# Reordering the delta stage's prologue across the tensor, scalar and vector engines, and moving the zero fill of the MoE slot buffers into the attention stage

A Trainium2 kernel in raw Bass, reviewed for correctness before it was run.

## The reference

~~~python
import numpy as np
import jax
import jax.numpy as jnp
def _softmax(x, axis=-1):
    return jax.nn.softmax(x, axis=axis)
def _gelu(x):
    return jax.nn.gelu(x, approximate=True)
def _silu(x):
    return jax.nn.silu(x)
def _sigmoid(x):
    return jax.nn.sigmoid(x)
def _layernorm(x, axis=-1, eps=1e-05):
    m = jnp.mean(x, axis=axis, keepdims=True)
    v = jnp.var(x, axis=axis, keepdims=True)
    return (x - m) / jnp.sqrt(v + eps)
def _scatter_add(tgt, idx, src, axis=0):
    return tgt.at[idx].add(src)
def _segment_sum(src, seg, n):
    return jax.ops.segment_sum(src, seg, n)
kernel_name = 'mk_hybrid_d1_jaxref_r8_1d3fa1'
def setup_inputs(seed: int=0):
    np.random.seed(seed)
    _w = jnp.asarray
    def _L0_attn_a_setup():
        import jax, jax.numpy as jnp
        import numpy as np
        import math
        B, T, H = (2, 256, 256)
        NH = 16
        HS = H // NH
        ROPE_BASE = 10000.0
        def apply_rope(x):
            hs = x.shape[-1]
            t = jnp.arange(x.shape[2], dtype=jnp.float32)
            inv_freq = 1.0 / ROPE_BASE ** (jnp.arange(0, hs, 2, dtype=jnp.float32) / hs)
            ang = t[:, None] * inv_freq[None, :]
            cos, sin = (jnp.cos(ang), jnp.sin(ang))
            x1, x2 = (x[..., 0::2], x[..., 1::2])
            out_even = x1 * cos - x2 * sin
            out_odd = x1 * sin + x2 * cos
            return jnp.stack([out_even, out_odd], axis=-1).reshape(x.shape)
        key = jax.random.key(seed)
        ks = jax.random.split(key, 9)
        s = 1.0 / math.sqrt(H)
        inp = {'x': jax.random.normal(ks[0], (B, T, H), dtype=jnp.float32)}
        for i, name in enumerate(['q', 'k', 'v', 'o']):
            inp[f'W{name}'] = jax.random.normal(ks[1 + i], (H, H), dtype=jnp.float32) * s
            inp[f'b{name}'] = jax.random.normal(ks[5 + i], (H,), dtype=jnp.float32) * 0.01
        return inp
    _L0_attn_a_in = _L0_attn_a_setup()
    def _L0_attn_b_setup():
        import jax, jax.numpy as jnp
        import numpy as np
        from jax import lax
        B, S, HID = (4, 256, 256)
        NH, DK, DV = (32, 64, 64)
        KDIM, VDIM = (NH * DK, NH * DV)
        CONV_DIM = 2 * KDIM + VDIM
        K_CONV = 4
        EPS = 1e-06
        def _l2norm(x):
            return x * lax.rsqrt(jnp.sum(x * x, -1, keepdims=True) + EPS)
        key = jax.random.key(seed)
        ks = jax.random.split(key, 8)
        return {'hidden_states': jax.random.normal(ks[0], (B, S, HID), jnp.float32), 'w_qkvz': jax.random.normal(ks[1], (2 * KDIM + 2 * VDIM, HID), jnp.float32) * 0.02, 'w_ba': jax.random.normal(ks[2], (2 * NH, HID), jnp.float32) * 0.02, 'conv_w': jax.random.normal(ks[3], (CONV_DIM, 1, K_CONV), jnp.float32) * 0.5, 'A_log': jnp.log(jax.random.uniform(ks[4], (NH,), jnp.float32, 0.1, 16.0)), 'dt_bias': jnp.ones((NH,), jnp.float32), 'norm_weight': jnp.ones((DV,), jnp.float32), 'w_out': jax.random.normal(ks[5], (HID, VDIM), jnp.float32) * 0.02}
    _L0_attn_b_in = _L0_attn_b_setup()
    def _L0_ffn_setup():
        import jax, jax.numpy as jnp
        import numpy as np
        H = 256
        I = 176
        E = 16
        K = 2
        N_SHARED = 2
        IS = I * N_SHARED
        ROUTED_SCALE = 1.0
        CAPACITY = 128
        def _moe_forward(hidden_states, gate_w, w_gate, w_up, w_down, ws_gate, ws_up, ws_down):
            B, S, _ = hidden_states.shape
            x = hidden_states.reshape(-1, H)
            T = x.shape[0]
            logits = jnp.einsum('th,eh->te', x.astype(jnp.float32), gate_w.astype(jnp.float32))
            scores = jax.nn.softmax(logits, axis=-1)
            topk_w, topk_idx = jax.lax.top_k(scores, K)
            topk_w = (topk_w * ROUTED_SCALE).astype(x.dtype)
            flat_idx = topk_idx.reshape(-1)
            order = jnp.argsort(flat_idx)
            sorted_e = flat_idx[order]
            sorted_t = order // K
            counts = jnp.bincount(flat_idx, length=E)
            starts = jnp.cumsum(counts) - counts
            pos = jnp.arange(T * K) - starts[sorted_e]
            buf = jnp.zeros((E, CAPACITY, H), x.dtype).at[sorted_e, pos].set(x[sorted_t], mode='drop')
            g = jax.nn.silu(jnp.einsum('ech,ehi->eci', buf, w_gate))
            u = jnp.einsum('ech,ehi->eci', buf, w_up)
            expert_out = jnp.einsum('eci,eih->ech', g * u, w_down)
            gathered = expert_out[sorted_e, pos]
            out_flat = jnp.zeros((T * K, H), x.dtype).at[order].set(gathered)
            y = (out_flat.reshape(T, K, H) * topk_w[..., None]).sum(axis=1)
            sh = jnp.einsum('ti,ih->th', jax.nn.silu(x @ ws_gate) * (x @ ws_up), ws_down)
            return (y + sh).reshape(B, S, H)
        key = jax.random.key(seed)
        ks = jax.random.split(key, 8)
        B, S = (2, 128)
        scale = 0.02
        return {'hidden_states': jax.random.normal(ks[0], (B, S, H), jnp.float32), 'gate_w': jax.random.normal(ks[1], (E, H), jnp.float32) * scale, 'w_gate': jax.random.normal(ks[2], (E, H, I), jnp.float32) * scale, 'w_up': jax.random.normal(ks[3], (E, H, I), jnp.float32) * scale, 'w_down': jax.random.normal(ks[4], (E, I, H), jnp.float32) * scale, 'ws_gate': jax.random.normal(ks[5], (H, IS), jnp.float32) * scale, 'ws_up': jax.random.normal(ks[6], (H, IS), jnp.float32) * scale, 'ws_down': jax.random.normal(ks[7], (IS, H), jnp.float32) * scale}
    _L0_ffn_in = _L0_ffn_setup()
    _d = {'L0_attn_a_x': _L0_attn_a_in['x'], 'L0_attn_a_Wq': _L0_attn_a_in['Wq'], 'L0_attn_a_bq': _L0_attn_a_in['bq'], 'L0_attn_a_Wk': _L0_attn_a_in['Wk'], 'L0_attn_a_bk': _L0_attn_a_in['bk'], 'L0_attn_a_Wv': _L0_attn_a_in['Wv'], 'L0_attn_a_bv': _L0_attn_a_in['bv'], 'L0_attn_a_Wo': _L0_attn_a_in['Wo'], 'L0_attn_a_bo': _L0_attn_a_in['bo'], 'L0_attn_b_w_qkvz': _L0_attn_b_in['w_qkvz'], 'L0_attn_b_w_ba': _L0_attn_b_in['w_ba'], 'L0_attn_b_conv_w': _L0_attn_b_in['conv_w'], 'L0_attn_b_A_log': _L0_attn_b_in['A_log'], 'L0_attn_b_dt_bias': _L0_attn_b_in['dt_bias'], 'L0_attn_b_norm_weight': _L0_attn_b_in['norm_weight'], 'L0_attn_b_w_out': _L0_attn_b_in['w_out'], 'L0_ffn_gate_w': _L0_ffn_in['gate_w'], 'L0_ffn_w_gate': _L0_ffn_in['w_gate'], 'L0_ffn_w_up': _L0_ffn_in['w_up'], 'L0_ffn_w_down': _L0_ffn_in['w_down'], 'L0_ffn_ws_gate': _L0_ffn_in['ws_gate'], 'L0_ffn_ws_up': _L0_ffn_in['ws_up'], 'L0_ffn_ws_down': _L0_ffn_in['ws_down']}
    _x0 = _d['L0_attn_a_x']
    _d['L0_attn_a_x'] = jax.random.normal(jax.random.fold_in(jax.random.key(seed), 1), (4, 256, 256), dtype=_x0.dtype)
    del _x0
    return _d
def reference(L0_attn_a_x, L0_attn_a_Wq, L0_attn_a_bq, L0_attn_a_Wk, L0_attn_a_bk, L0_attn_a_Wv, L0_attn_a_bv, L0_attn_a_Wo, L0_attn_a_bo, L0_attn_b_w_qkvz, L0_attn_b_w_ba, L0_attn_b_conv_w, L0_attn_b_A_log, L0_attn_b_dt_bias, L0_attn_b_norm_weight, L0_attn_b_w_out, L0_ffn_gate_w, L0_ffn_w_gate, L0_ffn_w_up, L0_ffn_w_down, L0_ffn_ws_gate, L0_ffn_ws_up, L0_ffn_ws_down):
    def _L0_attn_a_ref(x, Wq, bq, Wk, bk, Wv, bv, Wo, bo):
        import jax, jax.numpy as jnp
        import numpy as np
        import math
        B, T, H = (2, 256, 256)
        NH = 16
        HS = H // NH
        ROPE_BASE = 10000.0
        def apply_rope(x):
            hs = x.shape[-1]
            t = jnp.arange(x.shape[2], dtype=jnp.float32)
            inv_freq = 1.0 / ROPE_BASE ** (jnp.arange(0, hs, 2, dtype=jnp.float32) / hs)
            ang = t[:, None] * inv_freq[None, :]
            cos, sin = (jnp.cos(ang), jnp.sin(ang))
            x1, x2 = (x[..., 0::2], x[..., 1::2])
            out_even = x1 * cos - x2 * sin
            out_odd = x1 * sin + x2 * cos
            return jnp.stack([out_even, out_odd], axis=-1).reshape(x.shape)
        Bsz, Tl, h = x.shape
        q = (x @ Wq + bq).reshape(Bsz, Tl, NH, HS).transpose(0, 2, 1, 3)
        k = (x @ Wk + bk).reshape(Bsz, Tl, NH, HS).transpose(0, 2, 1, 3)
        v = (x @ Wv + bv).reshape(Bsz, Tl, NH, HS).transpose(0, 2, 1, 3)
        q = apply_rope(q)
        k = apply_rope(k)
        scale = 1.0 / math.sqrt(HS)
        attn = jnp.einsum('bhqd,bhkd->bhqk', q, k) * scale
        attn = jax.nn.softmax(attn, axis=-1)
        tril = jnp.tril(jnp.ones((Tl, Tl), dtype=attn.dtype))
        attn = attn * tril[None, None, :, :]
        out = jnp.einsum('bhqk,bhkd->bhqd', attn, v)
        o = out.transpose(0, 2, 1, 3).reshape(Bsz, Tl, h)
        return o @ Wo + bo
    def _L0_attn_b_ref(hidden_states, w_qkvz, w_ba, conv_w, A_log, dt_bias, norm_weight, w_out):
        import jax, jax.numpy as jnp
        import numpy as np
        from jax import lax
        B, S, HID = (4, 256, 256)
        NH, DK, DV = (32, 64, 64)
        KDIM, VDIM = (NH * DK, NH * DV)
        CONV_DIM = 2 * KDIM + VDIM
        K_CONV = 4
        EPS = 1e-06
        def _l2norm(x):
            return x * lax.rsqrt(jnp.sum(x * x, -1, keepdims=True) + EPS)
        Bsz, Sl, _ = hidden_states.shape
        qkvz = (hidden_states @ w_qkvz.T).reshape(Bsz, Sl, NH, 2 * DK + 2 * DV)
        q, k, v, z = jnp.split(qkvz, [DK, 2 * DK, 2 * DK + DV], axis=-1)
        ba = (hidden_states @ w_ba.T).reshape(Bsz, Sl, NH, 2)
        b, a = (ba[..., 0], ba[..., 1])
        mixed = jnp.concatenate([q.reshape(Bsz, Sl, -1), k.reshape(Bsz, Sl, -1), v.reshape(Bsz, Sl, -1)], -1)
        mixed = jnp.swapaxes(mixed, 1, 2)
        mixed = lax.conv_general_dilated(mixed, conv_w, (1,), [(K_CONV - 1, 0)], dimension_numbers=('NCH', 'OIH', 'NCH'), feature_group_count=CONV_DIM)
        mixed = jnp.swapaxes(mixed, 1, 2)
        qf, kf, vf = jnp.split(mixed, [KDIM, 2 * KDIM], axis=-1)
        q = qf.reshape(Bsz, Sl, NH, DK)
        k = kf.reshape(Bsz, Sl, NH, DK)
        v = vf.reshape(Bsz, Sl, NH, DV)
        g = -jnp.exp(A_log) * jax.nn.softplus(a + dt_bias)
        beta = jax.nn.sigmoid(b)
        q = _l2norm(q) * DK ** (-0.5)
        k = _l2norm(k)
        qs = jnp.moveaxis(q, 1, 0)
        ks_ = jnp.moveaxis(k, 1, 0)
        vs = jnp.moveaxis(v, 1, 0)
        gs = jnp.moveaxis(g, 1, 0)
        bs = jnp.moveaxis(beta, 1, 0)
        def step(Sstate, xs):
            q_t, k_t, v_t, g_t, b_t = xs
            Sstate = Sstate * jnp.exp(g_t)[..., None, None]
            kv = jnp.einsum('bhk,bhkv->bhv', k_t, Sstate)
            delta = (v_t - kv) * b_t[..., None]
            Sstate = Sstate + k_t[..., :, None] * delta[..., None, :]
            o_t = jnp.einsum('bhk,bhkv->bhv', q_t, Sstate)
            return (Sstate, o_t)
        S0 = jnp.zeros((Bsz, NH, DK, DV), q.dtype)
        _, o = lax.scan(step, S0, (qs, ks_, vs, gs, bs))
        o = jnp.moveaxis(o, 0, 1)
        var = jnp.mean(o * o, -1, keepdims=True)
        o = o * lax.rsqrt(var + EPS) * norm_weight * jax.nn.sigmoid(z)
        return o.reshape(Bsz, Sl, VDIM) @ w_out.T
    def _L0_ffn_ref(hidden_states, gate_w, w_gate, w_up, w_down, ws_gate, ws_up, ws_down):
        import jax, jax.numpy as jnp
        import numpy as np
        H = 256
        I = 176
        E = 16
        K = 2
        N_SHARED = 2
        IS = I * N_SHARED
        ROUTED_SCALE = 1.0
        CAPACITY = 128
        def _moe_forward(hidden_states, gate_w, w_gate, w_up, w_down, ws_gate, ws_up, ws_down):
            B, S, _ = hidden_states.shape
            x = hidden_states.reshape(-1, H)
            T = x.shape[0]
            logits = jnp.einsum('th,eh->te', x.astype(jnp.float32), gate_w.astype(jnp.float32))
            scores = jax.nn.softmax(logits, axis=-1)
            topk_w, topk_idx = jax.lax.top_k(scores, K)
            topk_w = (topk_w * ROUTED_SCALE).astype(x.dtype)
            flat_idx = topk_idx.reshape(-1)
            order = jnp.argsort(flat_idx)
            sorted_e = flat_idx[order]
            sorted_t = order // K
            counts = jnp.bincount(flat_idx, length=E)
            starts = jnp.cumsum(counts) - counts
            pos = jnp.arange(T * K) - starts[sorted_e]
            buf = jnp.zeros((E, CAPACITY, H), x.dtype).at[sorted_e, pos].set(x[sorted_t], mode='drop')
            g = jax.nn.silu(jnp.einsum('ech,ehi->eci', buf, w_gate))
            u = jnp.einsum('ech,ehi->eci', buf, w_up)
            expert_out = jnp.einsum('eci,eih->ech', g * u, w_down)
            gathered = expert_out[sorted_e, pos]
            out_flat = jnp.zeros((T * K, H), x.dtype).at[order].set(gathered)
            y = (out_flat.reshape(T, K, H) * topk_w[..., None]).sum(axis=1)
            sh = jnp.einsum('ti,ih->th', jax.nn.silu(x @ ws_gate) * (x @ ws_up), ws_down)
            return (y + sh).reshape(B, S, H)
        return _moe_forward(hidden_states, gate_w, w_gate, w_up, w_down, ws_gate, ws_up, ws_down)
    x = L0_attn_a_x
    x = x + _L0_attn_a_ref(_layernorm(x, axis=-1), L0_attn_a_Wq, L0_attn_a_bq, L0_attn_a_Wk, L0_attn_a_bk, L0_attn_a_Wv, L0_attn_a_bv, L0_attn_a_Wo, L0_attn_a_bo)
    x = x + _L0_ffn_ref(_layernorm(x, axis=-1), L0_ffn_gate_w, L0_ffn_w_gate, L0_ffn_w_up, L0_ffn_w_down, L0_ffn_ws_gate, L0_ffn_ws_up, L0_ffn_ws_down)
    x = x + _L0_attn_b_ref(_layernorm(x, axis=-1), L0_attn_b_w_qkvz, L0_attn_b_w_ba, L0_attn_b_conv_w, L0_attn_b_A_log, L0_attn_b_dt_bias, L0_attn_b_norm_weight, L0_attn_b_w_out)
    x = x + _L0_ffn_ref(_layernorm(x, axis=-1), L0_ffn_gate_w, L0_ffn_w_gate, L0_ffn_w_up, L0_ffn_w_down, L0_ffn_ws_gate, L0_ffn_ws_up, L0_ffn_ws_down)
    return x
_drawn_inputs = setup_inputs
def setup_inputs(seed=0):
    import zlib
    import numpy as np
    out = dict(_drawn_inputs(seed))
    spreads = {'L0_attn_b_dt_bias': (1.0, 0.6), 'L0_attn_b_norm_weight': (1.0, 0.2)}
    factors = {'L0_attn_a_bq': 8.0,
     'L0_attn_a_bk': 8.0,
     'L0_attn_a_bv': 7.673,
     'L0_attn_a_bo': 4.838,
     'L0_ffn_gate_w': 8.0,
     'L0_ffn_w_gate': 8.0,
     'L0_ffn_w_up': 8.0,
     'L0_ffn_w_down': 8.0}
    for name, (base, spread) in spreads.items():
        noise = np.random.default_rng([zlib.crc32(name.encode()), seed]).standard_normal(out[name].shape)
        drawn = base * np.exp(spread * noise) if base else spread * noise
        out[name] = jnp.asarray(drawn.astype(out[name].dtype))
    for name, factor in factors.items():
        out[name] = (out[name] * factor).astype(out[name].dtype)
    return out
~~~

## The kernel before

This version passed the check below.

Parts that the change does not touch are left out, as marked.

~~~python
import numpy as np
import concourse.bass as bass
from concourse import mybir
from contextlib import ExitStack, contextmanager
F32 = mybir.dt.float32
BF16 = mybir.dt.bfloat16
U32 = mybir.dt.uint32
ALU = mybir.AluOpType
ACT = mybir.ActivationFunctionType
AX = mybir.AxisListType
P = 128
B, T, H = 4, 256, 256
NT = B * T // P
KC = H // P
LN_EPS = 1e-5
NHA, HSA = 16, 16
HPT = P // HSA
VPITCH = P + HSA
E, I, CAP = 16, 176, 128
IS = 2 * I
IH = I // 2
SHC = [(0, 128), (128, 128), (256, 96)]
NH, D = 32, 64
NP = NH // 2
TAPS = 4
PADT = T + TAPS - 1
GEPS = 1e-6
# ... lines 28 to 32 left out
@contextmanager
def semaphores(nc):
    taken = []
    def take(name):
        taken.append(nc.alloc_semaphore(name=name))
        return taken[-1]
    yield take
    nc.all_engine_barrier()
    nc.clear_and_free_semaphores(taken)
    nc.all_engine_barrier()
def stage_load(k, I_):
    nc = k.nc
    with semaphores(nc) as take, nc.Block() as block:
        loaded = take("common_loaded")
        @block.sync
        def _(sp):
            xs = I_["x"].rearrange("b (h p) d -> p (b h) d", p=P)
            sp.dma_start(k.X[:, :, :], xs).then_inc(loaded, 16)
            for dst, src in ((k.ident, "ident"), (k.tri_incl, "tri_incl"), (k.tri_strict, "tri_strict")):
                sp.dma_start(dst[:, :], I_[src]).then_inc(loaded, 16)
            for bufs in k.bufs:
                sp.dma_start(bufs.rearrange("(p r) d -> p (r d)", p=P), I_["zeros"]).then_inc(loaded, 16)
            sp.wait_ge(loaded, 4 * 16 + 16 * len(k.bufs))
        @block.gpsimd
        def _(pool):
            pool.memset(k.eps[:, :], LN_EPS)
def stage_attention_a(k, I_):
    nc, X, ident, PS = k.nc, k.X, k.ident, k.PS
    NS = NHA
    with semaphores(nc) as take, ExitStack() as ctx:
        def sb(name, shape, dt=F32):
            return ctx.enter_context(nc.sbuf_tensor(name, shape, dt))
        def sem(name):
            return take(name)
        w_qkv = sb("a_w_qkv", [P, KC, 3 * H])
        b_qkv = sb("a_b_qkv", [P, 3 * H])
        w_o = sb("a_w_o", [P, KC, H])
        b_o = sb("a_b_o", [P, H])
        cos = sb("a_cos", [P, 2, 2, HSA])
        sin = sb("a_sin", [P, 2, 2, HSA])
        head_rows = sb("a_head_rows", [P, HPT])
        stats = sb("a_stats", [P, NT, 6])
        mv = sb("a_mv", [P, NT, 2])
        std = sb("a_std", [P, NT])
        rstd = sb("a_rstd", [P, NT])
        xn = sb("a_xn", [P, 2, H])
        xT = sb("a_xT", [P, KC, T])
        qk = sb("a_qk", [P, 2, 2 * H])
        qk_cos = sb("a_qk_cos", [P, 2, 2 * H])
        qk_sin = sb("a_qk_sin", [P, 2, 2 * H])
        qT = sb("a_qT", [P, 2, 2, T])
        kT = sb("a_kT", [P, 2, 2, HPT, T])
        v_pad = sb("a_v_pad", [P, 2, 2, 2, HPT * VPITCH])
        neg_max = sb("a_neg_max", [P, 4, 2])
        row_sum = sb("a_row_sum", [P, 4, 2])
        row_inv = sb("a_row_inv", [P, 4, 2])
        probs = sb("a_probs", [P, 3, 2, T])
        probsT = sb("a_probsT", [P, 2, 2, 2, T])
        oT = sb("a_oT", [P, 2, T])
        y = sb("a_y", [P, 2, H])
        loaded = sem("a_loaded")
        v_zero = sem("a_v_zero")
        stats_done = sem("a_stats_done")
        mv_done = sem("a_mv_done")
        std_done = sem("a_std_done")
        rstd_done = sem("a_rstd_done")
        xn_done = sem("a_xn_done")
        xT_in_psum = sem("a_xT_in_psum")
        xT_done = sem("a_xT_done")
        qkv_in_psum = sem("a_qkv_in_psum")
        qk_done = sem("a_qk_done")
        rope_parts = sem("a_rope_parts")
        rope_done = sem("a_rope_done")
        qkT_in_psum = sem("a_qkT_in_psum")
        qT_done = sem("a_qT_done")
        kT_done = sem("a_kT_done")
        scores_done = sem("a_scores_done")
        max_done = sem("a_max_done")
        exp_done = sem("a_exp_done")
        inv_done = sem("a_inv_done")
        probs_done = sem("a_probs_done")
        probsT_in_psum = sem("a_probsT_in_psum")
# ... lines 115 to 118 left out
        y_in_psum = sem("a_y_in_psum")
        y_done = sem("a_y_done")
        x_done = sem("a_x_done")
        SC = [PS[:, j, :].rearrange("p (h t) -> p h t", h=2) for j in range(3)]
        TR = [PS[:, 3 + j, :].rearrange("p (h c t) -> p h c t", h=2, c=2) for j in range(2)]
        OT = [PS[:, 5, 0:T], PS[:, 6, 0:T]]
        BANK = PS[:, 7, :]
        QKT = BANK.rearrange("p (u n t) -> p u n t", u=2, n=2)
        YB = BANK.rearrange("p (n d) -> p n d", n=2)
        def first(i):
            return isinstance(i, int) and i == 0
        with nc.Block() as block:
            @block.sync
            def _(sp):
                for dst, name in ((w_qkv, "a_w_qkv"), (w_o, "a_w_o"), (cos, "a_cos"), (sin, "a_sin"),
                                  (head_rows, "a_head_rows")):
                    sp.dma_start(dst[tuple(slice(None) for _ in dst.shape)], I_[name]).then_inc(loaded, 16)
                sp.dma_start(b_qkv[:, :], I_["a_b_qkv"].partition_broadcast(P)).then_inc(loaded, 16)
                sp.dma_start(b_o[:, :], I_["a_b_o"].partition_broadcast(P)).then_inc(loaded, 16)
                sp.wait_ge(loaded, 7 * 16)
            @block.gpsimd
            def _(pool):
                pool.memset(v_pad[:, :, :, :, :], 0.0).then_inc(v_zero, 1)
            @block.tensor
            def _(pe):
                pe.wait_ge(loaded, 7 * 16)
                def scores(i, par, s):
                    hp, qt = s // 2, s % 2
                    if s == 0:
                        pe.wait_ge(qT_done, i + 1)
                        pe.wait_ge(kT_done, i * 2 + 2)
                        if not first(i):
                            pe.wait_ge(exp_done, i * 2 * NS)
                    if s >= 3:
                        pe.wait_ge(exp_done, i * 2 * NS + 2 * (s - 2))
                    u, r = hp // 4, 2 * hp % HPT
                    pe.matmul(SC[s % 3], qT[:, par, u, qt * P:(qt + 1) * P], kT[:, par, u, r:r + 2, :],
                              start=True, stop=True).then_inc(scores_done, 1)
                def turn_probs(i, s):
                    qt = s % 2
                    pe.wait_ge(probs_done, i * 2 * NS + 2 * (s + 1))
                    if s == 0 and not first(i):
                        pe.wait_ge(diag_done, i * NS)
                        pe.wait_ge(full_done, i * (NS // 2))
# ... lines 163 to 183 left out
                def turn_input(i):
                    pe.wait_ge(xn_done, i * 2 + 2)
                    if not first(i) and not first(i - 1):
                        pe.wait_ge(y_done, i - 1)
                    for n in range(2):
# ... lines 189 to 226 left out
                def batch(i, par, ahead=True):
                    scores(i, par, 0)
                    for s in range(NS + 4):
# ... lines 230 to 235 left out
                        if ahead:
# ... lines 237 to 246 left out
                            if s == 16:
                                turn_qk(i + 1, 1)
                        if s == 1 and not first(i):
                            project_out(i - 1)
                turn_input(0)
# ... lines 252 to 263 left out
            def _(act):
                def exps(i, s):
                    act.wait_ge(max_done, i * NS + s + 1)
                    if s == 0 and not first(i):
                        act.wait_ge(probsT_in_psum, i * NS)
                    if s >= 3:
# ... lines 270 to 274 left out
                def full_block(i, hp):
                    act.wait_ge(diag_done, i * NS + 2 * hp + 2)
                    if hp >= 2 or not first(i):
                        act.wait_ge(av_done, i * (NS // 2) + hp - 1)
                    nc.scalar.copy(probsT[:, hp % 2, :, 0, P:T], TR[1][:, :, 0, :]).then_inc(full_done, 1)
# ... lines 280 to 287 left out
                def batch(i, par, ahead=True):
                    for s in range(NS + 2):
# ... lines 290 to 293 left out
                        if s == 11:
                            act.wait_ge(av_done, i * (NS // 2) + 4)
                            if not first(i):
                                act.wait_ge(y_in_psum, i)
                            nc.scalar.copy(oT[:, 0, :], OT[0]).then_inc(oT_done, 1)
# ... lines 299 to 312 left out
            def _(dve):
                dve.wait_ge(loaded, 7 * 16)
                dve.wait_ge(v_zero, 1)
                def row_max(i, s):
# ... lines 317 to 327 left out
                def diag_block(i, s):
                    hp, qt = s // 2, s % 2
                    dve.wait_ge(probsT_in_psum, i * NS + s + 1)
                    if qt == 0 and (hp >= 2 or not first(i)):
                        dve.wait_ge(av_done, i * (NS // 2) + hp - 1)
                    nc.vector.tensor_tensor(probsT[:, hp % 2, :, qt, qt * P:(qt + 1) * P],
# ... lines 334 to 343 left out
                def layer_norm(i):
                    if not first(i):
                        dve.wait_ge(xT_in_psum, i)
                    for n in range(2):
# ... lines 348 to 392 left out
                def batch(i, par, ahead=True):
                    for s in range(NS + 2):
# ... lines 395 to 400 left out
                        if ahead:
# ... lines 402 to 411 left out
                            if s == 17:
                                spread_k(i + 1, 1 - par)
                        if s == 2 and not first(i):
                            add_out(i - 1)
                layer_norm(0)
# ... lines 417 to 429 left out
def stage_moe(k, I_, run, bufs, outs):
    nc, X, ident, PS = k.nc, k.X, k.ident, k.PS
    EG = 4
    with semaphores(nc) as take, ExitStack() as ctx:
        def sb(name, shape, dt=F32):
            return ctx.enter_context(nc.sbuf_tensor(f"m{run}_{name}", shape, dt))
# ... lines 436 to 441 left out
        w_su = sb("w_su", [P, KC, IS])
        w_sd = sb("w_sd", [P, len(SHC), H])
        w_gu = sb("w_gu", [P, EG, KC * 2 * I])
        w_d = sb("w_d", [IH, EG, 2 * H])
# ... lines 446 to 453 left out
        def load_experts(sp, g, up_done, down_done):
            for j in range(EG):
                if up_done is not None:
                    sp.wait_ge(up_done, g * EG - EG + j + 1)
                sp.dma_start(w_gu[:, j:j + 1, :], I_["m_w_gu"].rearrange("e p n -> p e n")[:, bass.ds(g * EG + j, 1), :])\
                    .then_inc(gu_loaded[j], 16)
                if down_done is not None:
                    sp.wait_ge(down_done, g * EG - EG + j + 1)
                sp.dma_start(w_d[:, j:j + 1, :], I_["m_w_d"].rearrange("e p n -> p e n")[:, bass.ds(g * EG + j, 1), :])\
                    .then_inc(d_loaded[j], 16)
        TH = NT * P // 2
        NCH = len(SHC)
        UP = [(PS[:, 0, :], PS[:, 1, :]), (PS[:, 2, :], PS[:, 3, :])]
# ... lines 467 to 509 left out
        with ExitStack() as c1:
            def sb1(name, shape, dt=F32):
                return c1.enter_context(nc.sbuf_tensor(f"m{run}_{name}", shape, dt))
# ... lines 513 to 550 left out
            LG = PS[:, 4, 0:NT * E].rearrange("p (n e) -> p n e", e=E)
            RK = PS[:, 5, 0:NT * E].rearrange("p (n e) -> p n e", e=E)
# ... lines 553 to 660 left out
        with ExitStack() as c2:
            def sb2(name, shape, dt=F32):
                return c2.enter_context(nc.sbuf_tensor(f"m{run}_{name}", shape, dt))
# ... lines 664 to 682 left out
            with nc.Block() as block:
                @block.gpsimd
                def _(pool):
                    for q in range(2):
                        for n in range(NT):
                            pool.indirect_dma_start(
                                out=bufs[:, :], out_offset=bass.IndirectOffsetOnAxis(ap=slot_in[:, q, n:n + 1], axis=0),
                                in_=xn[:, n, :], in_offset=None, bounds_check=E * CAP - 1,
                                oob_is_err=False).then_inc(scattered, 16)
                    pool.wait_ge(scattered, 16 * 2 * NT)
                @block.sync
                def _(sp):
                    def load_rows(g, j):
                        sp.dma_start(rows[:, j, :], bufs[bass.ds((g * EG + j) * CAP, CAP), :])\
                            .then_inc(rows_loaded[j], 16)
                    def store(g, j):
# ... lines 699 to 781 left out
        with ExitStack() as c3:
            got = c3.enter_context(nc.sbuf_tensor(f"m{run}_got", [P, NT, 2, H], F32))
# ... lines 784 to 822 left out
LEVELS = [2, 4, 8, 16, 32]
NG = 4
WPAIR = KC * 4 * P + 3 * TAPS
def stage_delta(k, I_):
    nc, X, ident, PS = k.nc, k.X, k.ident, k.PS
    NL = len(LEVELS)
    with semaphores(nc) as take, ExitStack() as ctx:
        def sb(name, shape, dt=F32):
            return ctx.enter_context(nc.sbuf_tensor("d_" + name, shape, dt))
# ... lines 832 to 854 left out
        with ExitStack() as c1:
            def sb1(name, shape, dt=F32):
                return c1.enter_context(nc.sbuf_tensor("d_" + name, shape, dt))
# ... lines 858 to 886 left out
            BA = PS[:, 4, :].rearrange("p (n c) -> p n c", n=NT)
# ... lines 888 to 994 left out
        LT = sb("LT", [P, NG, B, P])
        AT = sb("AT", [P, NG, B, P])
        TT = sb("TT", [P, NG, B, P])
        TN = sb("TN", [P, NG, B, P])
# ... lines 999 to 1012 left out
        proj_done = sem("proj_done")
        pad_done = sem("pad_done")
        z_in_psum = sem("z_in_psum")
        z_tanh_done = sem("z_tanh_done")
        w_gated_done = sem("w_gated_done")
        conv_step = [sem(f"conv_step{j}") for j in range(3)]
# ... lines 1019 to 1026 left out
        qkT_in_psum = sem("qkT_in_psum")
        qkT_done = sem("qkT_done")
        g_tri_done = sem("g_tri_done")
        decay_in_psum = sem("decay_in_psum")
# ... lines 1031 to 1033 left out
        LT_done = sem("LT_done")
        AT_done = sem("AT_done")
        picked_done = sem("picked_done")
        pairs_done = sem("pairs_done")
# ... lines 1038 to 1068 left out
        G = [four(4 + q) for q in range(NG)]
        LOW, HIGH = slice(0, D), slice(D, P)
        with nc.Block() as block:
# ... lines 1072 to 1087 left out
                sp.dma_start(w_out[:, :].unsqueeze(1), wo_src(NP - 1)).then_inc(wo_loaded, 16)
            @block.tensor
            def _(pe):
                def pairs_to(n):
                    return min(n, NP) if isinstance(n, int) else n
                def project(p, par, m):
                    j, half = m // 2, m % 2
                    if m == 0:
                        pe.wait_ge(w_loaded[par], (p - par) * 8 + 16)
                    if m < 4:
                        after_qkT(p, m)
                    else:
                        pe.wait_ge(pad_done, p * 6 + m - 3)
                    for c in range(KC):
                        w0 = (c * 4 + j) * P
                        last = pe.matmul(PS[:, m % 4, :], w_pair[:, par, w0:w0 + P],
                                         xT[:, c, half * 512:(half + 1) * 512],
                                         start=(c == 0), stop=(c == KC - 1))
                    last.then_inc(proj_done, 1)
                def after_qkT(p, m):
                    if not (isinstance(p, int) and p == 0):
                        pe.wait_ge(qkT_done, (p - 1) * 4 + [3, 4, 1, 2][m])
                def project_z(p, par, m):
                    for n in range(4 * m, 4 * m + 4):
                        for c in range(KC):
                            w0 = (c * 4 + 3) * P
                            if n == 4 * m and c == 0:
                                pe.wait_ge(pad_done, pairs_to(p + 2) * 6)
                            last = pe.matmul(PS[:, 2 + m, n % 4 * P:(n % 4 + 1) * P],
                                             xT[:, c, n * P:(n + 1) * P], w_pair[:, par, w0:w0 + P],
                                             start=(c == 0), stop=(c == KC - 1))
                    last.then_inc(z_in_psum, 1)
                def to_tokens(p, m):
                    j, half = m // 2, m % 2
                    pe.wait_ge(conv_step[j], (p + 1) * TAPS)
                    if m < 4:
                        if isinstance(p, int) and p == 0:
                            pe.wait_ge(pad_done, 6)
                        elif isinstance(p, int) and p == 1:
                            pe.wait_ge(AT_done, 2 * NG)
                        else:
                            pe.wait_ge(x_done, (p - 2) * 4 + m + 1)
                    else:
                        pe.wait_ge(qk_tok_done, p * 4 + m - 3)
                    flat = conv[:, j, :, :].rearrange("p b t -> p (b t)")
                    for n in range(4):
                        t0 = (4 * half + n) * P
                        last = pe.transpose(PS[:, m % 4, n * P:(n + 1) * P], flat[:, t0:t0 + P], ident[:, :])
                    last.then_inc(tok_in_psum, 1)
                def to_channels(p, m):
                    pe.wait_ge(qk_tok_done, p * 4 + [3, 4, 4, 4][m])
                    if m >= 2:
                        pe.wait_ge(v_tok_done, p * 2 + m - 1)
                    for n in range(4):
                        last = pe.transpose(PS[:, (m + 2) % 4, n * P:(n + 1) * P],
                                            qk_tok[:, m // 2, 4 * (m % 2) + n, :], ident[:, :])
                    last.then_inc(qkT_in_psum, 1)
                def decays(p, q):
                    pe.wait_ge(g_tri_done, p * NG + q + 1)
                    if q == 0:
                        pe.wait_ge(pad_done, pairs_to(p + 2) * 6)
                        pe.wait_ge(z_tanh_done, p * 2 + 2)
                    pe.matmul(PS[:, q, :], after[:, :], g_tri[:, q, :, :].rearrange("p b t -> p (b t)"),
                              start=True, stop=True).then_inc(decay_in_psum, 1)
                def products_of(p, par, m):
                    q, pairb = m // 2, m % 2
                    hd, ch = q // 2, q % 2
                    if m < 4:
                        pe.wait_ge(decay_done, p * NG + m + 1)
                        if m == 0:
                            pe.wait_ge(qkT_done, p * 4 + 4)
                    else:
                        pe.wait_ge(AT_done, p * 2 * NG + m - 3)
                    for e in range(2):
                        n = 2 * (2 * pairb + e) + ch
                        rows = qkT[hd * D:(hd + 1) * D, par, n, :, :]
                        last = pe.matmul(PS[:, m % 4, e * 2 * P:(e + 1) * 2 * P], rows[:, 0, :],
                                         rows.rearrange("p a t -> p (a t)"), start=True, stop=True)
                    last.then_inc(kk_in_psum, 1)
                def turn(p, lv, q):
# ... lines 1168 to 1230 left out
                def recur(p, par, ahead2, ahead):
# ... lines 1232 to 1278 left out
                    if ahead:
                        for m in range(2):
                            project_z(p + 1, 1 - par, m)
                        for q in range(NG):
                            decays(p + 1, q)
                    for hd in range(2):
                        pe.wait_ge(u_done, p * NG + 2 + hd + 1)
                        out_rows(2 * hd + 1)
                def turn_out(p, m):
                    if m == 0:
                        pe.wait_ge(AT_done, pairs_to(p + 2) * 2 * NG)
                    pe.wait_ge(o_out_done, p * 2 + m + 1)
                    for n in range(4 * m, 4 * m + 4):
                        last = pe.transpose(PS[:, m, n % 4 * P:(n % 4 + 1) * P], o_out[:, n, :], ident[:, :])
                    last.then_inc(oT_in_psum, 1)
                def project_out(p, m):
                    if m == 0:
                        pe.wait_ge(w_gated_done, p + 1)
                        pe.wait_ge(oT_done, p * 2 + 2)
                    for n in (2 * m, 2 * m + 1):
                        last = pe.matmul(PS[:, m, n % 2 * H:(n % 2 + 1) * H], oT[:, n * P:(n + 1) * P],
                                         w_gated[:, :], start=True, stop=True)
                    last.then_inc(y_in_psum, 1)
                def products(p, par):
                    for m in range(2 * NG):
                        products_of(p, par, m)
                def pair(p, par, ahead2=True, ahead=True, behind=True):
                    invert(p, par, ahead, behind)
                    recur(p, par, ahead2, ahead)
                    if ahead:
                        products(p + 1, 1 - par)
                for m in range(6):
                    project(0, 0, m)
                for m in range(6):
                    to_tokens(0, m)
                for m in range(4):
                    to_channels(0, m)
                for m in range(6):
                    project(1, 1, m)
                for m in range(2):
                    project_z(0, 0, m)
                for q in range(NG):
                    decays(0, q)
                products(0, 0)
                pair(0, 0, behind=False)
                with pe.Fori(0, NP // 2 - 2) as i:
                    pair(2 * i + 1, 1)
                    pair(2 * i + 2, 0)
                pair(NP - 3, 1)
                pair(NP - 2, 0, ahead2=False)
                pair(NP - 1, 1, ahead2=False, ahead=False)
                for m in range(2):
                    turn_out(NP - 1, m)
                for m in range(4):
                    project_out(NP - 1, m)
            @block.scalar
            def _(act):
                def copy_projected(p, m):
                    j, half = m // 2, m % 2
                    if m % 2 == 0 and not (isinstance(p, int) and p == 0):
                        act.wait_ge(conv_step[j], p * TAPS)
                    act.wait_ge(proj_done, p * 6 + m + 1)
                    nc.scalar.copy(pad[:, j, 2 * half:2 * half + 2, TAPS - 1:PADT],
                                   PS[:, m % 4, :].rearrange("p (b t) -> p b t", b=2)).then_inc(pad_done, 1)
                def tanh_z(p, par, m):
                    act.wait_ge(z_in_psum, p * 2 + m + 1)
                    nc.scalar.activation(z_tanh[:, par, 4 * m:4 * m + 4, :], four(2 + m), ACT.Tanh, scale=0.5)\
                        .then_inc(z_tanh_done, 1)
                def square_of(p, m):
                    act.wait_ge(tok_in_psum, p * 6 + m + 1)
                    if not (isinstance(p, int) and p == 0 and m < 2):
                        act.wait_ge(ssum_done, p * 4 + m - 1)
                    nc.scalar.activation(square[:, m % 2], four(m), ACT.Square,
# ... lines 1352 to 1355 left out
                def copy_qkT(p, par, m):
                    act.wait_ge(qkT_in_psum, p * 4 + m + 1)
                    nc.scalar.copy(qkT[:, par, 4 * (m % 2):4 * (m % 2) + 4, 1 - m // 2, :], four((m + 2) % 4))\
                        .then_inc(qkT_done, 1)
                def first_tap(p, par, j):
                    w0 = KC * 4 * P + j * TAPS + TAPS - 1
                    if not (isinstance(p, int) and p == 0):
                        act.wait_ge(tok_in_psum, (p - 1) * 6 + 2 * j + 2)
                    act.wait_ge(pad_done, p * 6 + 2 * j + 2)
                    nc.scalar.activation(conv[:, j], pad[:, j, :, TAPS - 1:TAPS - 1 + T], ACT.Copy,
                                         scale=w_pair[:, par, w0:w0 + 1]).then_inc(conv_step[j], 1)
                def exp_decay(p, q):
                    act.wait_ge(decay_in_psum, p * NG + q + 1)
                    nc.scalar.activation(decay[:, q], four(q), ACT.Exp).then_inc(decay_done, 1)
# ... lines 1370 to 1389 left out
                def recur(p, par, ahead2, ahead):
                    def run_ahead(m):
                        if ahead2:
                            copy_projected(p + 2, m)
                    for hd in range(2):
                        copy_first(p, 2 * hd, hd)
# ... lines 1396 to 1408 left out
                        run_ahead(m)
                    act.wait_ge(wo_loaded, p * 16 + 16)
                    nc.scalar.activation(w_gated[:, :], w_out[:, :], ACT.Copy, scale=gate_w[:, 0:1])\
                        .then_inc(w_gated_done, 1)
                    if ahead:
                        for m in range(2):
                            tanh_z(p + 1, 1 - par, m)
                        for q in range(NG):
                            exp_decay(p + 1, q)
                    act.wait_ge(o_tok_done, p * NG + NG)
                    nc.scalar.activation(o_square[:, :, :], o_tok[:, :, :], ACT.Square,
                                         scale=float(D) ** -0.5).then_inc(o_square_done, 1)
                def copy_oT(p):
                    for m in range(2):
                        act.wait_ge(oT_in_psum, p * 2 + m + 1)
                        nc.scalar.copy(oT[:, 512 * m:512 * (m + 1)], PS[:, m, :]).then_inc(oT_done, 1)
                def pair(p, par, ahead2=True, ahead=True, behind=True):
                    invert(p, par, ahead, behind)
                    recur(p, par, ahead2, ahead)
                act.wait_ge(pads_zero, 1)
                for m in range(6):
                    copy_projected(0, m)
                for j in range(3):
                    first_tap(0, 0, j)
                for m in range(4):
                    square_of(0, m)
                for m in range(2):
                    copy_v(0, 0, m)
                for m in range(4):
                    copy_qkT(0, 0, m)
                for m in range(6):
                    copy_projected(1, m)
                for m in range(2):
                    tanh_z(0, 0, m)
                for q in range(NG):
                    exp_decay(0, q)
                pair(0, 0, behind=False)
                with act.Fori(0, NP // 2 - 2) as i:
                    pair(2 * i + 1, 1)
                    pair(2 * i + 2, 0)
                pair(NP - 3, 1)
                pair(NP - 2, 0, ahead2=False)
                pair(NP - 1, 1, ahead2=False, ahead=False)
                copy_oT(NP - 1)
            @block.vector
            def _(dve):
                def conv_tap(p, par, j, step):
                    tap = TAPS - 1 - step
                    w0 = KC * 4 * P + j * TAPS + tap
                    dve.wait_ge(conv_step[j], p * TAPS + step)
                    nc.vector.scalar_tensor_tensor(
                        out=conv[:, j], in0=pad[:, j, :, tap:tap + T], scalar=w_pair[:, par, w0:w0 + 1],
                        in1=conv[:, j], op0=ALU.mult, op1=ALU.add).then_inc(conv_step[j], 1)
                def lengths(p, m):
                    dve.wait_ge(square_done, p * 4 + m + 1)
                    nc.vector.tensor_reduce(ssum[:, m, :], square[:, m % 2].rearrange("p n (h d) -> p (n h) d", h=2),
                                            AX.X, ALU.add).then_inc(ssum_done, 1)
                def unit(p, m):
                    dve.wait_ge(rnorm_done, p * 4 + m + 1)
                    nc.vector.tensor_tensor(
# ... lines 1469 to 1483 left out
                def weigh_qk(p, m):
# ... lines 1485 to 1487 left out
                    nc.vector.tensor_tensor(AT[:, q, 2 * pairb:2 * pairb + 2, :], prod[:, :, 1, :],
                                            decay_incl[:, q, 2 * pairb:2 * pairb + 2, :], ALU.mult)\
                        .then_inc(AT_done, 1)
                def pick_pairs(p, q):
                    dve.wait_ge(LT_done, (p * NG + q) * B + B)
                    nc.vector.tensor_tensor(TT[:, q], LT[:, q], bc(pair_mask[:, :], 1, B), ALU.mult)\
                        .then_inc(picked_done, 1)
                def sum_out(p):
                    dve.wait_ge(o_square_done, p + 1)
                    nc.vector.tensor_reduce(o_sum[:, :], o_square[:, :, :].rearrange("p n (h d) -> p (n h) d", h=2),
                                            AX.X, ALU.add).then_inc(o_sum_done, 1)
                def products(p):
                    for q in range(NG):
                        weigh_kk(p, 2 * q)
# ... lines 1502 to 1504 left out
                        weigh_qk(p, 2 * q + 1)
                        if q == 1 and not (isinstance(p, int) and p == 0):
                            sum_out(p - 1)
                def invert(p, par, ahead, behind):
                    for lv in range(NL):
                        for q in range(NG):
# ... lines 1511 to 1517 left out
                            if ahead and lv == 3 and q in (0, 2):
                                unit(p + 1, q // 2)
                            if ahead and lv == 4 and q < 2:
                                unit(p + 1, 2 + q)
                        for q in range(NG):
                            dve.wait_ge(delta_in_psum, (p * NL + lv) * NG + q + 1)
# ... lines 1524 to 1526 left out
                        if ahead and lv in (2, 3):
                            for m in range(2):
                                lengths(p + 1, 2 * (lv - 2) + m)
                def by_head(t, p, hd, ch):
                    return bc(t[:, bass.ds(2 * p + hd, 1), ch:NT:2].rearrange("p o n -> p (o n)"), 2, D)
# ... lines 1532 to 1567 left out
                    for m in range(2):
                        nc.vector.scalar_tensor_tensor(out=o_out[:, 4 * m:4 * m + 4, :],
                                                       in0=z_tanh[:, par, 4 * m:4 * m + 4, :], scalar=1.0,
                                                       in1=o_out[:, 4 * m:4 * m + 4, :], op0=ALU.add,
                                                       op1=ALU.mult).then_inc(o_out_done, 1)
                def add_out(p, m):
                    dve.wait_ge(y_in_psum, p * 4 + m + 1)
                    xs = X[:, 2 * m:2 * m + 2, :]
                    nc.vector.tensor_tensor(xs, xs, PS[:, m, :].rearrange("p (n d) -> p n d", n=2), ALU.add)\
                        .then_inc(x_done, 1)
                def pair(p, par, ahead=True, behind=True):
                    invert(p, par, ahead, behind)
                    recur(p, par)
                    if ahead:
                        products(p + 1)
                    else:
                        sum_out(p)
                for j in range(3):
                    for step in range(1, TAPS):
                        conv_tap(0, 0, j, step)
                for m in range(4):
                    lengths(0, m)
                    unit(0, m)
                products(0)
                pair(0, 0, behind=False)
                with dve.Fori(0, NP // 2 - 2) as i:
                    pair(2 * i + 1, 1)
                    pair(2 * i + 2, 0)
                pair(NP - 3, 1)
                pair(NP - 2, 0)
                pair(NP - 1, 1, ahead=False)
                gate_out(NP - 1, 1)
                for m in range(4):
                    add_out(NP - 1, m)
            @block.gpsimd
            def _(pool):
                def make_g_tri(p, q):
                    hd, ch = q // 2, q % 2
                    if not (isinstance(p, int) and p == 0):
                        pool.wait_ge(decay_in_psum, (p - 1) * NG + q + 1)
                    col = g[:, bass.ds(2 * p + hd, 1), ch:NT:2].rearrange("p o n -> p (o n)")
                    pool.tensor_tensor(g_tri[:, q], bc(k.tri_incl[:, :], 1, B), bc(col, 2, P), ALU.mult)\
                        .then_inc(g_tri_done, 1)
# ... lines 1611 to 1673 left out
def build(nc, I_, out):
    k = Core()
    k.nc = nc
    k.bufs = [nc.dram_tensor(f"slot_rows{run}", [E * CAP, H], F32).ap() for run in range(2)]
    results = [nc.dram_tensor(f"slot_results{run}", [E * CAP, H], F32).ap() for run in range(2)]
    with ExitStack() as ctx:
        def sb(name, shape):
            return ctx.enter_context(nc.sbuf_tensor(name, shape, F32))
# ... lines 1682 to 1686 left out
        k.PS = ctx.enter_context(nc.psum_tensor("psum", [P, 8, 512], F32))
        stage_load(k, I_)
        stage_attention_a(k, I_)
        stage_moe(k, I_, 0, k.bufs[0], results[0])
        stage_delta(k, I_)
        stage_moe(k, I_, 1, k.bufs[1], results[1])
        with semaphores(nc) as take, nc.Block() as block:
            stored = take("stored_out")
# ... lines 1695 to 1698 left out
def host_constants():
# ... lines 1700 to 1715 left out
    out["m_expert_no"] = np.tile(np.arange(E, dtype=f), (P, 1))
    out["zeros"] = np.zeros((P, E * CAP * H // P), f)
    out["after"] = np.ascontiguousarray(np.tril(np.ones((P, P), f), -1))
    i, j = np.arange(P)[:, None], np.arange(P)[None, :]
# ... lines 1720 to 1723 left out
def lay_out(x):
# ... lines 1725 to 1737 left out
    gu = np.concatenate([g[m + "w_gate"], g[m + "w_up"]], 2)
    down = np.zeros((len(SHC) * P, H), np.float32)
    down[:IS] = g[m + "ws_down"]
    out.update({
# ... lines 1742 to 1745 left out
        "m_w_su": c(g[m + "ws_up"].reshape(KC, P, IS).transpose(1, 0, 2)),
        "m_w_sd": c(down.reshape(len(SHC), P, H).transpose(1, 0, 2)),
    })
    d = "L0_attn_b_"
# ... lines 1750 to 1761 left out
def kernel(**inputs):
# ... lines 1763 to 1766 left out
    I_ = {n: nc.dram_tensor("in_" + n, a.shape, mybir.dt.from_np(a.dtype), kind="ExternalInput").ap()
          for n, a in arrays.items()}
    out = nc.dram_tensor("out_x", [B, T, H], F32, kind="ExternalOutput").ap()
# ... lines 1770 to 1773 left out
~~~

## The change

The zero fill of the two DRAM slot buffers leaves the load stage and runs on the sync queue behind attention, where nothing else needs that queue. In the delta stage, pair 0's decays and products now come before pair 1's projections, so the vector engine can reach the first inversion sooner. The first convolution tap is issued as soon as its two projections are copied, and the row-length reductions run one step ahead of the normalisations. The PSUM bank waits of pairs 0 and 1 are rewritten for the new order.

~~~diff
--- before.py
+++ after.py
@@ -49,11 +49,9 @@
             xs = I_["x"].rearrange("b (h p) d -> p (b h) d", p=P)
             sp.dma_start(k.X[:, :, :], xs).then_inc(loaded, 16)
             for dst, src in ((k.ident, "ident"), (k.tri_incl, "tri_incl"), (k.tri_strict, "tri_strict")):
                 sp.dma_start(dst[:, :], I_[src]).then_inc(loaded, 16)
-            for bufs in k.bufs:
-                sp.dma_start(bufs.rearrange("(p r) d -> p (r d)", p=P), I_["zeros"]).then_inc(loaded, 16)
-            sp.wait_ge(loaded, 4 * 16 + 16 * len(k.bufs))
+            sp.wait_ge(loaded, 4 * 16)
         @block.gpsimd
         def _(pool):
             pool.memset(k.eps[:, :], LN_EPS)
 def stage_attention_a(k, I_):
@@ -90,8 +88,9 @@
         probsT = sb("a_probsT", [P, 2, 2, 2, T])
         oT = sb("a_oT", [P, 2, T])
         y = sb("a_y", [P, 2, H])
         loaded = sem("a_loaded")
+        slots_zero = sem("a_slots_zero")
         v_zero = sem("a_v_zero")
         stats_done = sem("a_stats_done")
         mv_done = sem("a_mv_done")
         std_done = sem("a_std_done")
@@ -135,8 +134,11 @@
                     sp.dma_start(dst[tuple(slice(None) for _ in dst.shape)], I_[name]).then_inc(loaded, 16)
                 sp.dma_start(b_qkv[:, :], I_["a_b_qkv"].partition_broadcast(P)).then_inc(loaded, 16)
                 sp.dma_start(b_o[:, :], I_["a_b_o"].partition_broadcast(P)).then_inc(loaded, 16)
                 sp.wait_ge(loaded, 7 * 16)
+                for bufs in k.bufs:
+                    sp.dma_start(bufs.rearrange("(p r) d -> p (r d)", p=P), I_["zeros"]).then_inc(slots_zero, 16)
+                sp.wait_ge(slots_zero, 16 * len(k.bufs))
             @block.gpsimd
             def _(pool):
                 pool.memset(v_pad[:, :, :, :, :], 0.0).then_inc(v_zero, 1)
             @block.tensor
@@ -1104,9 +1106,11 @@
                                          xT[:, c, half * 512:(half + 1) * 512],
                                          start=(c == 0), stop=(c == KC - 1))
                     last.then_inc(proj_done, 1)
                 def after_qkT(p, m):
-                    if not (isinstance(p, int) and p == 0):
+                    if isinstance(p, int) and p == 1:
+                        pe.wait_ge(AT_done, 2 * NG)
+                    elif not (isinstance(p, int) and p == 0):
                         pe.wait_ge(qkT_done, (p - 1) * 4 + [3, 4, 1, 2][m])
                 def project_z(p, par, m):
                     for n in range(4 * m, 4 * m + 4):
                         for c in range(KC):
@@ -1123,9 +1127,10 @@
                     if m < 4:
                         if isinstance(p, int) and p == 0:
                             pe.wait_ge(pad_done, 6)
                         elif isinstance(p, int) and p == 1:
-                            pe.wait_ge(AT_done, 2 * NG)
+                            pe.wait_ge(pad_done, 12)
+                            pe.wait_ge(z_tanh_done, 2)
                         else:
                             pe.wait_ge(x_done, (p - 2) * 4 + m + 1)
                     else:
                         pe.wait_ge(qk_tok_done, p * 4 + m - 3)
@@ -1143,9 +1148,11 @@
                                             qk_tok[:, m // 2, 4 * (m % 2) + n, :], ident[:, :])
                     last.then_inc(qkT_in_psum, 1)
                 def decays(p, q):
                     pe.wait_ge(g_tri_done, p * NG + q + 1)
-                    if q == 0:
+                    if isinstance(p, int) and p == 0:
+                        pe.wait_ge(qkT_done, 4)
+                    elif q == 0:
                         pe.wait_ge(pad_done, pairs_to(p + 2) * 6)
                         pe.wait_ge(z_tanh_done, p * 2 + 2)
                     pe.matmul(PS[:, q, :], after[:, :], g_tri[:, q, :, :].rearrange("p b t -> p (b t)"),
                               start=True, stop=True).then_inc(decay_in_psum, 1)
@@ -1312,15 +1319,15 @@
                 for m in range(6):
                     to_tokens(0, m)
                 for m in range(4):
                     to_channels(0, m)
+                for q in range(NG):
+                    decays(0, q)
+                products(0, 0)
                 for m in range(6):
                     project(1, 1, m)
                 for m in range(2):
                     project_z(0, 0, m)
-                for q in range(NG):
-                    decays(0, q)
-                products(0, 0)
                 pair(0, 0, behind=False)
                 with pe.Fori(0, NP // 2 - 2) as i:
                     pair(2 * i + 1, 1)
                     pair(2 * i + 2, 0)
@@ -1425,24 +1432,24 @@
                 def pair(p, par, ahead2=True, ahead=True, behind=True):
                     invert(p, par, ahead, behind)
                     recur(p, par, ahead2, ahead)
                 act.wait_ge(pads_zero, 1)
-                for m in range(6):
-                    copy_projected(0, m)
                 for j in range(3):
+                    copy_projected(0, 2 * j)
+                    copy_projected(0, 2 * j + 1)
                     first_tap(0, 0, j)
                 for m in range(4):
                     square_of(0, m)
                 for m in range(2):
                     copy_v(0, 0, m)
                 for m in range(4):
                     copy_qkT(0, 0, m)
+                for q in range(NG):
+                    exp_decay(0, q)
                 for m in range(6):
                     copy_projected(1, m)
                 for m in range(2):
                     tanh_z(0, 0, m)
-                for q in range(NG):
-                    exp_decay(0, q)
                 pair(0, 0, behind=False)
                 with act.Fori(0, NP // 2 - 2) as i:
                     pair(2 * i + 1, 1)
                     pair(2 * i + 2, 0)
@@ -1584,11 +1591,13 @@
                         sum_out(p)
                 for j in range(3):
                     for step in range(1, TAPS):
                         conv_tap(0, 0, j, step)
-                for m in range(4):
-                    lengths(0, m)
-                    unit(0, m)
+                for m in range(5):
+                    if m < 4:
+                        lengths(0, m)
+                    if m:
+                        unit(0, m - 1)
                 products(0)
                 pair(0, 0, behind=False)
                 with dve.Fori(0, NP // 2 - 2) as i:
                     pair(2 * i + 1, 1)
~~~

## The check

The check is the build for the chip, then a run in the instruction-level simulator with its race detector on. The run must end, and the outputs must be finite and agree with the reference within bounds. The ways it can end:

A. it passes
B. a data race: two accesses to the same memory (SBUF, PSUM or DRAM) that nothing orders, a PSUM bank conflict among them
C. a semaphore race: a wait that different increments can meet, or an increment or clear that is not ordered with a wait and can change what the wait sees
D. deadlock or hang: instructions wait on each other for ever, whether the build finds the cycle, the simulator stops, or the run times out
E. NaN or inf turns up in an output or on the way
F. wrong values: finite, but they differ from the reference by more than the check allows
G. a read of memory that was never written or still holds another tile's data, or an access out of bounds
H. the build refuses the kernel: no space, an operand or instruction that the hardware rules do not allow, or a check of the builder such as low-precision accumulation
I. the chip stops the program with an error

## The review, before the run

The riskiest part is PSUM banks 0–3 in the delta prologue, because the order of their users changed. The PE order is now project(0), to_tokens(0), to_channels(0), decays(0), products(0), project(1), project_z(0), then pair(0).

**Banks, user by user**
- decays(0,q) writes bank q after `pe.wait_ge(qkT_done, 4)`. The four copy_qkT reads cover banks 2, 3, 0, 1. Earlier readers are closed by waits PE already made in to_channels: `qk_tok_done` up to 4 for the unit reads, `v_tok_done` 1 and 2 for copy_v.
- products_of(0,m), m<4, waits `decay_done` m+1, so exp_decay has left bank m. For m≥4 it waits `AT_done` m-3, as before.
- project(1,m), m<4, now waits `AT_done` ≥ 2*NG = 8. weigh_qk increments it once for each of the eight products, so every vector read of pair 0's products is over. m=4 and 5 wait `pad_done` 7 and 8.
- project_z(0,m) writes banks 2 and 3 after `pad_done` ≥ pairs_to(2)*6 = 12. All copies of project(1) are then done.
- to_tokens(1,m), m<4, waits `pad_done` 12 and `z_tanh_done` 2. The last readers are copy_projected(1) for banks 0 and 1 and tanh_z(0) for banks 2 and 3. The dropped `AT_done` wait is already implied by project(1) on the same engine.
- project(2) and later use the old branches. Loop values of `p` are not ints, so the special cases for 0 and 1 cannot catch them.

**Deadlock**
- Scalar order is copy/first_tap by j, squares, copy_v, copy_qkT, exp_decay(0), copy_projected(1), tanh_z(0). exp_decay needs decays(0), which needs only `g_tri_done` and the four earlier copy_qkT.
- project(1) needs the vector engine's products(0). Those need pair 0's products and decays, and nothing from project(1). copy_projected(1,2j) needs `conv_step[j]` ≥ 4, reached long before.
- Vector order is lengths 0, 1, unit 0, lengths 2, unit 1, lengths 3, unit 2, unit 3. lengths(1) needs square_of(0,1), which has no `ssum_done` wait. square_of 2 and 3 need `ssum_done` 1 and 2, both issued before the units that could block. to_tokens(0,4) needs `qk_tok_done` 1, and no length needs to_tokens 4 or 5.

**SBUF reuse**
- `pad[:, j]`: first_tap(0,0,j) waits `pad_done` 2j+2. Later copies write another j, and pair 1's copies wait for all four conv steps.
- `square[:, m % 2]`: protected by `ssum_done`. `ssum` has a row per m, and the steady state already issues lengths 0 and 1 before unit 0.
- `conv_step[j]` has increments from two engines, but each waits for the preceding count, so no wait can be met by the wrong one.
- `qk_tok`: unit(1) follows products(0) on the vector engine, which still follows to_channels(0) through `kk_in_psum`.

**Slot buffers**
- stage_load now issues four DMAs (X and three constants) and waits 4*16, which is exact.
- `slots_zero` gets 2*16 and sync waits `16 * len(k.bufs)` before the block ends. Attention never touches the buffers, and the stage's all-engine barrier precedes the first scatter in MoE. The semaphore comes from `take`, so it is cleared after that barrier.
- Shapes are the old ones: 16*128*256/128 = 4096 floats per partition.

**Numerics**: the operations, operands and start/stop flags are unchanged, only their order, so neither new NaN nor drift is expected.

**Least trusted place**: the omitted gpsimd prologue and the omitted sync loads of `w_pair`. project_z(0) now runs after products(0). If the reload of `w_pair` parity 0 used a decay or product count as a proxy for the end of project_z, it would now race. A wait on `z_in_psum` or anything later in the z chain keeps working. The gpsimd work for pair 0 must already give the reciprocal lengths before the decay masks, or the old order could not have run.

Chances: A 89%, B 4%, C 1%, D 3%, E 0.5%, F 1%, G 0.5%, H 0.5%, I 0.5%.

Forecast: A

## The result

The version passed the check.

## Which parts matter

Each of these was run through the same check:

- the change without its part at lines 139 to 1108 (from `@block.gpsimd`) of the kernel before: produced NaN or inf ("NonfiniteError: slot_rows0 has 1792 nan elements, 5.46875%")
- the change without its part at lines 1127 to 1147 (from `pe.wait_ge(AT_done, 2 * NG)`) of the kernel before: deadlocked ("DeadlockException: Deadlock detected! / simulate(): machine quiescent with 21 timeline(s) still parked — deadlock: /   core 0 I-10893: parked on SemWait { wait: SyncWait { sync_type: semaphore, id: 118, ant_name: Some("d_z_in_psum"), wait_mode: sem_ge_reg, wait_value: None, wait_reg: Some("SP_tmp_3154") }, receive_overhead_ns: 0 }")

## Why

The change has two halves, the slot fill and the delta prologue. One run with a part left out speaks to each.

**Slot buffers.** stage_load no longer fills them, so the four remaining DMAs match `sp.wait_ge(loaded, 4 * 16)`. In attention, two fills raise `slots_zero` to 32 and `sp.wait_ge(slots_zero, 16 * len(k.bufs))` waits for exactly that. The barrier that `semaphores` runs on exit then separates the fills from the scatter in MoE.

The fill is needed. Without the new fill (and with the old `after_qkT`) the run stopped with "slot_rows0 has 1792 nan elements, 5.46875%". 1792 elements are 7 rows of 256, and the percentage gives 32768 elements in all, which is the `CAP` = 128 rows of one `load_rows` read. That fits an expert block with 7 rows the scatter never filled.

**Decays before pair 1's projections.** On PE, `decays(0, q)` now comes before `project(1, 1, m)` and `project_z(0, 0, m)`. On ACT, `exp_decay(0, q)` comes before `copy_projected(1, m)` and `tanh_z(0, 0, m)`.

The old wait would have asked for `pad_done` 12 and `z_tanh_done` 2 at the first decay. Increments 7 to 12 of `pad_done` come from `copy_projected(1, m)`. Those copies need `project(1, 1, m)`, which stands behind the decay on PE, and on ACT they stand behind exponentials that need the same decay. So the decay would wait for work queued behind it.

The run that kept the old waits in `to_tokens` and `decays` deadlocked. Its printed line shows sync parked on `d_z_in_psum`. In the printed code only `project_z` raises that semaphore, and it is later still on PE, so sync is a victim and not the holder.

The new `pe.wait_ge(qkT_done, 4)` asks only for the four `copy_qkT` calls, which are earlier on ACT. It covers those copies' reads of banks 2, 3, 0 and 1. The earlier readers of these banks are covered by the waits already passed in `to_channels`.

**Pair 1's projections after pair 0's products.** `project(1, 1, m)` for m below 4 overwrites banks last filled by products 4 to 7. `pe.wait_ge(AT_done, 2 * NG)` asks for all 8 increments of pair 0. The old threshold, `qkT_done` of at most 4, is already met there and would not hold PE until the vector engine had read those products. The likely result is a data race on banks 0 to 3 (not run: the run that restored the old line failed in the slot buffers, before the delta stage).

**Pair 1's token transposes.** For the first four (m below 4), the banks were last read by `copy_projected(1, 4)` and `copy_projected(1, 5)` (banks 0 and 1) and by `tanh_z(0, 0, m)` (banks 2 and 3). The new waits are `pad_done` 12 and `z_tanh_done` 2. `project_z(0, 0, 0)` has already waited for `pad_done` 12 on PE. The absence of the tanh wait alone was not run.

**ACT and DVE order.** Each `first_tap(0, 0, j)` waits for `pad_done` 2j+2, which the two copies just before it supply. `lengths(0, 1)` before `unit(0, 0)` is safe because `square_of(0, 0)` and `square_of(0, 1)` have no `ssum_done` wait, and `lengths` writes its own row `ssum[:, m, :]`.

**Not settled.** Each left-out run drops two edits at once, so `after_qkT` and `to_tokens` have no result of their own. The sync and gpsimd code of the delta stage is mostly left out above. No run shows whether the new order is faster.

## On a chip

The Trainium skill's page on PSUM says that two engines on one bank and quadrant at once raise an error on the chip, two reads included, and nothing shown says whether the simulator's detector covers two reads. Among the printed accesses to banks 0 to 3, the visible waits leave no such pair in the new prologue. The gain in time, which is the aim of the change, was not measured in anything shown.

## The review in hindsight

The forecast was right. The step that decided it was tracing PE and ACT together for deadlock: "exp_decay needs decays(0), which needs only `g_tri_done` and the four earlier copy_qkT." The run that kept the old `decays` and `to_tokens` waits deadlocked, and the old `to_tokens` wait is already met once `project(1,m)` has passed, so the rewritten `decays` wait is what lets the new order run.

The bank-by-bank walk also carried weight. It saw that `AT_done` 8 now stands before `project(1,m)` and that the dropped wait in `to_tokens` is "already implied by project(1) on the same engine". No run isolates those two points.

Its least trusted place, the gpsimd prologue and the reload of `w_pair` on sync, stayed open because those lines are left out. It said that "A wait on `z_in_psum` or anything later in the z chain keeps working". The deadlock message does show sync waiting on `d_z_in_psum`, which agrees, though it does not say which transfer that wait guards.

One small gap: the slot section checked the order and the counts of the fills but did not say why a fill is needed. The run without the new fill shows that `load_rows` reads rows the scatter leaves unwritten.

## What to carry to other kernels

When work moves earlier on an engine, list every wait inside it and check that each increment it needs comes from work that is still ahead of it on every queue involved. Here an old bank wait, kept in the new order, asked for copies queued behind it, and the run deadlocked. Check too that the wait put in its place still covers the bank's last readers. When an initialisation moves to a later stage, check that it finishes before its first consumer and that its count leaves the old wait: without the new fill, the slot buffer was read where nothing had been written.
